# A change to a kernel

A Trainium2 kernel in raw Bass. Each change is traced through the code before it is run; then its result is given, and at the end why.

## The inputs

The reference program's inputs, by name, type and shape:

~~~text
x: float32 [12500, 128]
src: int32 [200000]
dst: int32 [200000]
edge_attr_4: float32 [200000, 4]
edge_weight: float32 [200000]
node_vec1: float32 [12500, 1]
L0_gnn_sc_ws: float32 [32, 32]
L0_gnn_sc_wv: float32 [32, 32]
L0_gnn_lin1_ws: float32 [32, 32]
L0_gnn_lin1_wv: float32 [32, 32]
L0_gnn_fc_w1: float32 [8, 64]
L0_gnn_fc_w2: float32 [64, 64]
L0_gnn_fc_w3: float32 [64, 128]
L0_gnn_lin2_ws: float32 [64, 32]
L0_gnn_lin2_wv: float32 [64, 32]
L0_gnn_alpha_w: float32 [64, 1]
~~~

## The kernel

This version passes the check below. Parts that the changes do not touch are left out, as marked.

~~~python
# ... lines 1 to 4 stand in the diff
F32 = mybir.dt.float32
I32 = mybir.dt.int32
ALU = mybir.AluOpType
ACT = mybir.ActivationFunctionType
AX_X = mybir.AxisListType.X
P = 128
NODES, DIM = 12500, 128
EDGES = 200000
MUL, RBF, HID = 32, 8, 64
CUTOFF = 6.0
EPS = 1e-5
TILES = 6
GROUP = TILES * P
SLOTS = 4
QUAD = SLOTS * GROUP
ITERS = EDGES // QUAD
assert EDGES - ITERS * QUAD <= GROUP
SEGS = 16
SEG = QUAD // SEGS
# ... lines 24 to 26 left out
GROUPS = (ITERS + 1) * SLOTS
OFFSET = [u * GROUP for u in range(SLOTS)]
PAIRS = TILES // 2
META = 5 * TILES
HALVES = 2
NEAR = P // HALVES
# ... lines 33 to 38 stand in the diff
REST = NBLK - STEPS * NB
# ... lines 40 to 45 stand in the diff
SPAN = 4 * CUTOFF
TINY = 2e-5 / SPAN
# ... lines 48 to 53 stand in the diff
def gnn_kernel(nc, x, src, dst, sh, dist, node_vec, sc_ws, sc_wv, lin1_ws, lin1_wv,
               fc_w1, fc_w2, fc_w3, lin2_ws, lin2_wv, alpha_w, out):
    lin_table = nc.dram_tensor("lin_table", [NODES, DIM], F32, kind="Internal").ap()
    near_table = nc.dram_tensor("near_table", [GROUPS * P], F32, kind="Internal").ap()
    key_table = nc.dram_tensor("key_table", [GROUPS * GROUP], F32, kind="Internal").ap()
    def node_rows(table, step):
        return table[bass.ds(step * (NB * P), NB * P), :].rearrange("(b p) d -> p b d", p=P)
    def rest_rows(table, j):
        lo = (STEPS * NB + j) * P
# ... lines 63 to 66 left out
    def padded(b):
        return (b * P + group_blocks()[b][1]) * GROUP > EDGES
    def window_steps(b):
# ... lines 70 to 79 stand in the diff
        agg = sb("agg", [P, (NBLK + 1) * COLS])
        skip = sb("skip", [P, NBLK * DIM])
        ident = sb("ident", [P, P])
        iota1 = sb("iota1", [P, P])
# ... lines 84 to 99 left out
        near_at = sb("near_at", [P, 1])
        win_at = sb("win_at", [P, 1])
        at_lo = sb("at_lo", [P, GROUPS])
        at_hi = sb("at_hi", [P, GROUPS])
# ... lines 104 to 110 stand in the diff
            def sem(name):
                return st.enter_context(nc.semaphore(name))
            XB, HB, OB = 6, 3, 3
            xq = s1("xq", [P, XB, NB, DIM])
# ... lines 115 to 168 left out
            CLEAR_POOL = AGG * 3 // 4
            PIECES = 16
# ... lines 171 to 173 left out
            with nc.Block() as block:
                @block.sync
                def _(sp):
# ... lines 177 to 189 left out
                    def weights():
# ... lines 191 to 200 left out
                        for m in range(3):
# ... lines 202 to 204 left out
                            lo = (1 + MUL, 0, MUL)[m]
# ... lines 206 to 218 left out
                    sp.dma_start(w_lin1[0:MUL, 0:MUL], lin1_ws).then_inc(w_lin1_in, 16)
                    for m in range(3):
                        lo = (m + 1) * MUL
                        sp.dma_start(w_lin1[MUL + m:DIM:3, lo:lo + MUL], lin1_wv).then_inc(w_lin1_in, 16)
                    load_x(3)
                    load_x(4)
# ... lines 225 to 232 stand in the diff
                    sp.wait_ge(weights_zeroed, 6)
                    for n in range(STEPS + 1):
                        if n + 2 + XB <= STEPS:
                            sp.wait_ge(h_ready, n + 3)
# ... lines 237 to 243 stand in the diff
                def _(pool):
                    def normalize(n):
                        pool.wait_ge(mean_ready, n + 1)
                        at_least(pool, transposed, n - 1)
# ... lines 248 to 461 left out
        with ExitStack() as st:
            def s2(name, shape, dt=F32):
                return sb(name, shape, dt, st)
            sems = []
            def sem(name):
# ... lines 467 to 476 stand in the diff
            back = s2("back", [P, 1])
            near_lo = s2("near_lo", [P, GB, HALVES])
            near_node_i = s2("near_node_i", [P, GB, NEAR * HALVES], I32)
            near_key = s2("near_key", [P, GB, NEAR * HALVES])
            near_sums = s2("near_sums", [P, 2, MSG + 1])
            far_hot = s2("far_hot", [P, SLOTS, P])
# ... lines 483 to 493 left out
            lin_sh = s2("lin_sh", [P, TILES, 3, MUL])
            dot = s2("dot", [P, TILES, MUL])
            lin_sh0 = s2("lin_sh0", [P, 2, TILES, DIM])
            w_s = s2("w_s", [P, TILES, MUL])
# ... lines 498 to 505 left out
            ps_meta = st.enter_context(nc.psum_tensor("ps_meta", [P, 512], F32))
            ps_k, ps_quot = ps_meta[:, SLOTS * META:SLOTS * META + SEG], ps_meta[:, 512 - SEG:]
            assert SLOTS * META + 2 * SEG <= 512
# ... lines 509 to 519 stand in the diff
            h1_done, h1_ready, h2_done, h2_ready = sem("h1_done"), sem("h1_ready"), sem("h2_done"), sem("h2_ready")
            w_ready, w_read, msg_ready, sums_ready = sem("w_ready"), sem("w_read"), sem("msg_ready"), sem("sums_ready")
            onehot_ready, lin_sh_ready, dot_ready = sem("onehot_ready"), sem("lin_sh_ready"), sem("dot_ready")
            lin_sh0_ready, w_s_ready, o00_ready, o10_ready = (
# ... lines 524 to 530 stand in the diff
                sem("x_landed"), sem("centered"), sem("rows_turned"), sem("hT_ready"), sem("sc_done"), sem("sc_scaled"), sem("skip_ready"))
            def w_part(i):
# ... lines 533 to 540 stand in the diff
                return ps_slot(u)[:, 4 * TILES:]
# ... lines 542 to 553 stand in the diff
            def skip_block(i, b):
                return STEPS * NB + b if isinstance(i, int) else i * NB + (b - NB)
            KEY_STEPS = HALVES
# ... lines 557 to 562 left out
            def spread_m(ap):
                return ap.unsqueeze(2).to_broadcast([P, TILES, 3, MUL])
            with nc.Fori(0, passes):
# ... lines 566 to 591 stand in the diff
                            sp.dma_start(near_table[b * P * P:(b * P + n) * P].rearrange("(g e) -> g e", e=P), near_key[0:n, b, :]).then_inc(near_out, 16)
                            sp.wait_ge(key_step, KEY_STEPS * (b + 1))
                            sp.dma_start(key_table[b * P * GROUP:(b * P + n) * GROUP].rearrange("(g e) -> g e", e=GROUP),
                                         key_all[0:n, b % 2, :]).then_inc(key_out[b], 16)
# ... lines 596 to 662 stand in the diff
                        def layer1(i, k):
                            i, k = i + k // UNITS, k % UNITS
# ... lines 665 to 668 left out
                            rows = slice(k * 4 * RBF, (k + 1) * 4 * RBF)
# ... lines 670 to 733 left out
                        def body(i, share=False, last=False):
                            for u in range(SLOTS):
                                if share and u == 1:
                                    turn_rows(i)
                                layer3(i, u + 1)
                                near_layer(i, u)
                                if u > 0:
                                    node_layer(i, u - 1)
                                elif not isinstance(i, int) or i > 0:
                                    node_layer(i - 1, SLOTS - 1)
                                if not last or u + 3 <= SLOTS:
                                    layer1(i, u + 3)
                                if not last or u + 2 <= SLOTS:
                                    layer2(i, u + 2)
                                segment_sum(i, u)
                                if share and u == 1:
                                    skip_layer(i)
# ... lines 751 to 756 left out
                        node_layer(ITERS - 1, SLOTS - 1)
                        near_layer(ITERS, 0)
                        segment_sum(ITERS, 0)
# ... lines 760 to 769 stand in the diff
                            act.wait_ge(sine_ready, i + 1)
                            act.activation(frac[:, 1, :], frac[:, 1, :], ACT.Square).then_inc(square_ready, 1)
                        def silu1(i, k):
# ... lines 773 to 775 left out
                            act.activation(h1[:, k % 2, :], ps_h1[:, 0:UNIT], ACT.Silu,
                                           scale=float(RBF ** -0.5)).then_inc(h1_ready, 1)
                        def silu2(i, k):
                            i, k = i + k // UNITS, k % UNITS
                            act.wait_ge(h2_done, i * UNITS + k + 1)
# ... lines 781 to 794 stand in the diff
                            act.wait_ge(near_ready, n + 1)
                            at_least(act, l2_ready, n - 1)
                            act.activation(near_sums[:, u % 2, :], ps_near[:, 0:MSG + 1], ACT.Copy).then_inc(near_copied, 1)
                        def copy_sums(i, u):
                            act.wait_ge(sums_ready, i * SLOTS + u + 1)
                            act.activation(sumT[:, u % 2, :], ps_sumT, ACT.Copy).then_inc(sumT_ready, 1)
# ... lines 801 to 805 left out
                        def copy_rows(i):
                            act.wait_ge(rows_turned, i + 1)
                            blk, rows = skip_rows(i)[-1]
                            act.activation(hT_in[:, 0:blk * P + rows], ps_skip[:, 0:blk * P + rows], ACT.Copy).then_inc(hT_ready, 1)
                        def scale_sc(i):
                            act.wait_ge(sc_done, i + 1)
                            for b, rows in skip_rows(i):
# ... lines 813 to 834 stand in the diff
                                if share and u == 2:
                                    scale_sc(i)
                                if not last or u + 3 <= SLOTS:
                                    silu1(i, u + 3)
                                if not last or u + 2 <= SLOTS:
                                    silu2(i, u + 2)
                                if share and u == 0:
# ... lines 842 to 854 stand in the diff
                    def _(dve):
                        def advance():
                            dve.tensor_scalar(near_at[:], near_at[:], float(NEAR), None, ALU.add).then_inc(state_step, 1)
# ... lines 858 to 881 left out
                        def keys(b):
                            n = group_blocks()[b][1]
                            part = near_key[0:n, b, :]
# ... lines 885 to 888 left out
                            dve.scalar_tensor_tensor(out=part, in0=near_node[0:n, b, :], scalar=win_lo[0:n, b:b + 1], in1=part,
                                                     op0=ALU.is_ge, op1=ALU.mult).then_inc(near_step, 1)
                            if b >= 2:
                                dve.wait_ge(key_out[b - 2], 16)
                            for half in range(HALVES):
                                cols = slice(half * HALF_GROUP, (half + 1) * HALF_GROUP)
# ... lines 895 to 906 stand in the diff
                        keys(0)
                        def fractions(i):
                            dve.wait_ge(far_step, 2 * i + 1)
                            dve.tensor_scalar(far[:], far[:], TINY, FAR, ALU.max, ALU.min).then_inc(far_step, 1)
                            dve.wait_ge(far_step, 2 * i + 2)
                            dve.tensor_scalar(ps_k, far[:], per_turn[:, 0:1], ROUND, ALU.mult, ALU.add).then_inc(k_ready, 1)
# ... lines 913 to 919 left out
                            dve.scalar_tensor_tensor(out=frac[:, 0, :], in0=far[:], scalar=per_turn[:, 0:1], in1=ps_k,
                                                     op0=ALU.mult, op1=ALU.subtract).then_inc(frac_ready, 1)
                        def basis(i):
                            dve.wait_ge(square_ready, i + 1)
                            dve.wait_ge(quot_ready, i + 1)
                            dve.scalar_tensor_tensor(out=ps_quot, in0=frac[:, 1, :], scalar=-1.0, in1=ps_quot,
                                                     op0=ALU.add, op1=ALU.mult).then_inc(cut_ready, 1)
# ... lines 927 to 947 stand in the diff
                                far = dve.memset(far_hot[NEAR:, u, :], 0.0)
                            far.then_inc(far_ready, 1)
                            at_least(dve, near_ready, n - 1)
                            dve.wait_ge(meta_ready, n + 1)
                            dve.tensor_tensor(onehot[:, u % 2, h], iota1[:, 0:NEAR].unsqueeze(1).to_broadcast([P, TILES, NEAR])[:, h],
# ... lines 953 to 959 stand in the diff
                            scaled = lin_sh0[:, u % 2]
                            dve.wait_ge(w_ready, n + 1)
                            dve.wait_ge(lin_sh0_ready, n + 1)
# ... lines 963 to 969 stand in the diff
                            if sooner:
                                accumulate(*sooner)
                            dve.wait_ge(w_s_ready, n + 1)
                            dve.tensor_tensor(o01[:, h], spread_m(w_s[:])[:, h], sh_vec(u)[:, h], ALU.mult).then_inc(msg_ready, 1)
                        def skip_sum(i):
                            dve.wait_ge(sc_scaled, i + 1)
                            if isinstance(i, int):
                                for b, rows in skip_rows(i):
                                    lo = skip_block(i, b) * DIM
                                    last = dve.tensor_tensor(skip[0:rows, lo:lo + DIM], rows_in[0:rows, b, :], x_in[0:rows, b, :], ALU.add)
                            else:
                                last = dve.tensor_tensor(skip[:, bass.ds(skip_block(i, 0) * DIM, NB * DIM)], rows_in[:].rearrange("p b d -> p (b d)"),
                                                         x_in[:].rearrange("p b d -> p (b d)"), ALU.add)
                            last.then_inc(skip_ready, 1)
                        def accumulate(i, u):
# ... lines 985 to 989 left out
                            for k, (part, added) in enumerate(((at_lo, lo_added), (at_hi, agg_ready))):
                                rows = agg[:, bass.ds(blk * COLS + k * COLS, COLS)]
# ... lines 992 to 1033 stand in the diff
                nc.sync.sem_clear(range(sems[0].num, sems[0].num + len(sems)))
                nc.all_engine_barrier()
        with ExitStack() as st:
            def s3(name, shape, dt=F32):
                return sb(name, shape, dt, st)
            def sem(name):
                return st.enter_context(nc.semaphore(name))
            BY_ACT = 3
            count = s3("count", [P, NBLK])
            inv = s3("inv", [P, NBLK])
            scale = s3("scale", [P, NBLK])
# ... lines 1045 to 1061 left out
            with nc.Block() as block:
# ... lines 1063 to 1072 left out
                def _(dve):
# ... lines 1074 to 1083 left out
                    for n in range(STEPS + 1):
                        for j in range(BY_ACT if n < STEPS else 0, blocks(n)):
                            blk, rows = n * NB + j, slice(0, P if n < STEPS else REST_ROWS[j])
                            for part in range(2):
                                last = dve.scalar_tensor_tensor(out=in_parts(result[rows, blk, :])[part], in0=by_parts(whole[rows, blk, 1:COUNT])[part],
# ... lines 1089 to 1130 left out
~~~

## The check

Each version is built for the chip and then run in the instruction-level simulator with its race detector on. The run must end, and the outputs must be finite and agree with the reference within bounds. A version can fail by a data race, a semaphore race, a deadlock, NaN or inf, wrong values, a read of memory that it has not written, or a refusal by the build. The simulator fills memory that was never written with NaN and refuses most reads of bytes that still belong to an earlier tile.

## Change 1, to the kernel above

~~~diff
--- before.py
+++ after.py
@@ -1,4 +1,5 @@
 from contextlib import ExitStack
+from dataclasses import dataclass
 import numpy as np
 import concourse.bass as bass
 from concourse import mybir
@@ -33,6 +34,10 @@
 HALF_GROUP = GROUP // HALVES
 assert HALF_GROUP == UNIT == PAIRS * P
 NO_NODE = 1 << 20
+RING = 3
+BURSTS = (52, 48, 28)
+BATCH = 26
+assert sum(BURSTS) == P
 NBLK = -(-NODES // P)
 NB = 4
 STEPS = NBLK // NB
@@ -40,6 +45,7 @@
 REST_ROWS = [min(P, NODES - (STEPS * NB + j) * P) for j in range(REST)]
 MSG = 8 * MUL
 assert REST == 2 and NB == 4
+assert STEPS % RING == 0 and (ITERS - 2 - STEPS) % RING == 0
 ALPHA, COUNT, COLS = 0, DIM + 1, DIM + 2
 LAST_ROWS = 112
 assert PAIRS * LAST_ROWS >= EDGES - ITERS * QUAD and EDGES - ITERS * QUAD <= HALF_GROUP
@@ -48,6 +54,21 @@
 FAR = 65536.0 / SPAN
 ROUND = 1.5 * 2 ** 23
 TURN = float(np.nextafter(np.float32(2 * np.pi), np.float32(0)))
+@dataclass(frozen=True)
+class Turn:
+    i: object
+    phase: int
+    full: object
+    def ahead(self, k):
+        steps = self.phase + k
+        return Turn(self.i + k, steps % RING, self.full + steps // RING)
+    def by_rows(self):
+        return self.phase == 0 and not (isinstance(self.i, int) and self.i == 0)
+def turn_of(i):
+    return Turn(i, i % RING, i // RING)
+def turn_in(t, first, k):
+    start = turn_of(first)
+    return Turn(RING * t + first, start.phase, t + start.full).ahead(k)
 def at_least(eng, sem, value):
     if not isinstance(value, int) or value > 0:
         eng.wait_ge(sem, value)
@@ -70,10 +91,12 @@
         return sum(8 if padded(k) else 7 for k in range(b))
     def blocks(n):
         return NB if n < STEPS else REST
-    def by_unit(ap):
-        return ap.rearrange("p (h j) -> p h j", h=HALVES)
-    def edges(i, u):
-        return bass.ds(i * QUAD + OFFSET[u], GROUP)
+    def edges(i):
+        return bass.ds(i * QUAD, QUAD)
+    def src_rows(i):
+        return src[edges(i)].rearrange("(u h p j) -> p (u h) j", u=SLOTS, h=HALVES, j=PAIRS)
+    def by_halves(ap):
+        return ap.rearrange("p u (h j) -> p (u h) j", h=HALVES)
     with ExitStack() as top:
         def sb(name, shape, dt=F32, ctx=top):
             return ctx.enter_context(nc.sbuf_tensor(name, shape, dt))
@@ -104,7 +127,7 @@
         blk_f = sb("blk_f", [1, GROUPS])
         blk_i = sb("blk_i", [1, GROUPS], I32)
         passes_i = sb("passes_i", [1, 1], I32)
-        src_ix = sb("src_ix", [P, SLOTS, TILES], I32)
+        src_ix = sb("src_ix", [P, RING, SLOTS, TILES], I32)
         with ExitStack() as st:
             def s1(name, shape, dt=F32):
                 return sb(name, shape, dt, st)
@@ -225,8 +248,7 @@
                     load_x(5)
                     for b, n in group_blocks():
                         sp.dma_start(dst_i[0:n, b, :], dst[b * P * GROUP:(b * P + n) * GROUP].rearrange("(g e) -> g e", e=GROUP)).then_inc(dst_in[b], 16)
-                    for u in range(SLOTS):
-                        sp.dma_start(by_unit(src_ix[:, u, :]), src[edges(0, u)].rearrange("(h p j) -> p h j", h=HALVES, j=PAIRS)).then_inc(first_src, 16)
+                    sp.dma_start(by_halves(src_ix[:, 0]), src_rows(0)).then_inc(first_src, 16)
                     for n in range(2):
                         sp.wait_ge(h_ready, n + 1)
                         load_x(n + XB)
@@ -237,7 +259,7 @@
                             load_x(n + 2 + XB)
                         load_weights(n)
                         store(n)
-                    sp.wait_ge(first_src, 16 * SLOTS)
+                    sp.wait_ge(first_src, 16)
                     for b in range(OB):
                         sp.wait_ge(lin_stored[b], 16 * (len(range(b, STEPS, OB)) + (REST if b == STEPS % OB else 0)))
                 @block.gpsimd
@@ -467,10 +489,12 @@
                 sems.append(st.enter_context(nc.semaphore(name)))
                 return sems[-1]
             key_all = s2("key_all", [P, 2, GROUP])
-            meta = s2("meta", [P, SLOTS, META])
-            near_at_node = s2("near_at_node", [P, SLOTS])
-            lin_g = s2("lin_g", [P, SLOTS, TILES, DIM])
-            dist_in = s2("dist_in", [P, SEG])
+            harm = s2("harm", [P, RING, SLOTS, 4 * TILES])
+            key_of = s2("key_of", [P, RING, SLOTS, TILES])
+            near_at_node = s2("near_at_node", [P, RING, SLOTS])
+            lin_g = s2("lin_g", [P, SLOTS * TILES + 1, DIM])
+            row_ix = s2("row_ix", [1, P], I32)
+            dist_in = s2("dist_in", [P, RING, SEG])
             far = s2("far", [P, SEG])
             turn_half = s2("turn_half", [P, SEG])
             wrap = s2("wrap", [P, 1])
@@ -509,11 +533,15 @@
             ps_l2 = ps_sums[:, MSG:MSG + COLS]
             key_step = sem("key_step")
             key_out = [sem(f"key_out{b}") for b in range(GB)]
-            src_in = [sem(f"src_in{u}") for u in range(SLOTS)]
-            key_in = [sem(f"key_in{u}") for u in range(SLOTS)]
-            harm_in = [sem(f"harm_in{u}") for u in range(SLOTS)]
+            src_in = [sem(f"src_in{c}") for c in range(RING)]
+            key_in = [sem(f"key_in{c}") for c in range(RING)]
+            harm_in = [sem(f"harm_in{c}") for c in range(RING)]
+            near_in = [sem(f"near_in{c}") for c in range(RING)]
+            dist_landed = [sem(f"dist_landed{c}") for c in range(RING)]
+            row_ix_in = sem("row_ix_in")
+            row_landed = [sem(f"row_landed{k}") for k in range(len(BURSTS))]
             gathered = [sem(f"gathered{u}") for u in range(SLOTS)]
-            dist_landed, far_step, blk_ready = sem("dist_landed"), sem("far_step"), sem("blk_ready")
+            far_step, blk_ready = sem("far_step"), sem("blk_ready")
             far_set = sem("far_set")
             square_ready, cut_ready, half_ready = sem("square_ready"), sem("cut_ready"), sem("half_ready")
             k_ready, frac_ready, sine_ready, rbf_ready = sem("k_ready"), sem("frac_ready"), sem("sine_ready"), sem("rbf_ready")
@@ -524,7 +552,6 @@
                 sem("lin_sh0_ready"), sem("w_s_ready"), sem("o00_ready"), sem("o10_ready"))
             lo_added, agg_ready, meta_ready = sem("lo_added"), sem("agg_ready"), sem("meta_ready")
             near_ready, near_copied, sumT_ready, l2_ready = sem("near_ready"), sem("near_copied"), sem("sumT_ready"), sem("l2_ready")
-            near_in = [sem(f"near_in{u}") for u in range(SLOTS)]
             recip_done, quot_ready = sem("recip_done"), sem("quot_ready")
             state_step, near_step, near_out, far_ready, harm_ready = sem("state_step"), sem("near_step"), sem("near_out"), sem("far_ready"), sem("harm_ready")
             x_landed, centered, rows_turned, hT_ready, sc_done, sc_scaled, skip_ready = (
@@ -533,8 +560,22 @@
                 return ps_w[:, 0:TILES * P].rearrange("p (t w c) -> p t w c", t=TILES, c=MUL)[:, :, i, :]
             def held(i):
                 return slice(0, TILES, HALVES) if isinstance(i, int) and i == ITERS else slice(0, TILES)
-            def landed(i):
-                return 16 * (TILES * ITERS + PAIRS) if isinstance(i, int) and i == ITERS else 16 * TILES * (i + 1)
+            def landed(s, u):
+                if isinstance(s.i, int) and s.i == ITERS:
+                    return 16 * (TILES * ITERS + PAIRS)
+                return 16 * (TILES * (s.i + 1) - (s.full if u == SLOTS - 1 else 0))
+            def wait_rows(eng, s, u):
+                eng.wait_ge(gathered[u], landed(s, u))
+                if u == SLOTS - 1 and s.by_rows():
+                    for k, rows in enumerate(BURSTS):
+                        eng.wait_ge(row_landed[k], 16 * rows * s.full)
+            def slot_tiles(s, u):
+                first = u * TILES + (1 if u == SLOTS - 1 and s.by_rows() else 0)
+                return lin_g[:, first:first + TILES]
+            def loads(s):
+                return 16 * (s.full + 1)
+            def src_loads(s):
+                return 16 * (s.full + (1 if s.phase else 0))
             def ps_slot(u):
                 return ps_meta[:, u * META:(u + 1) * META]
             def ps_key(u):
@@ -542,12 +583,12 @@
             def harm_col(t):
                 return 4 * (t % HALVES * PAIRS + t // HALVES)
             def sh_vec(u):
-                harm = ps_slot(u)[:, 0:4 * TILES].rearrange("p (t m) -> p t m", m=4)
-                return harm[:, :, 1:4].unsqueeze(3).to_broadcast([P, TILES, 3, MUL])
-            def lin_s(u):
-                return lin_g[:, u, :, 0:MUL]
-            def lin_v(u):
-                return lin_g[:, u, :, MUL:].rearrange("p t (m c) -> p t m c", m=3)
+                in_psum = ps_slot(u)[:, 0:4 * TILES].rearrange("p (t m) -> p t m", m=4)
+                return in_psum[:, :, 1:4].unsqueeze(3).to_broadcast([P, TILES, 3, MUL])
+            def lin_s(s, u):
+                return slot_tiles(s, u)[:, :, 0:MUL]
+            def lin_v(s, u):
+                return slot_tiles(s, u)[:, :, MUL:].rearrange("p t (m c) -> p t m c", m=3)
             REST_X = 16 * REST
             def skip_rows(i):
                 return [(b, REST_ROWS[b]) for b in range(REST)] if isinstance(i, int) else [(b, P) for b in range(NB)]
@@ -566,26 +607,39 @@
                 with nc.Block() as block:
                     @block.sync
                     def _(sp):
-                        def load_src(i, u):
-                            sp.dma_start(by_unit(src_ix[:, u, :]), src[edges(i, u)].rearrange("(h p j) -> p h j", h=HALVES, j=PAIRS)).then_inc(src_in[u], 16)
-                        def load_harm(i, u):
-                            sp.dma_start(by_unit(meta[:, u, 0:4 * TILES]), sh[edges(i, u), :].rearrange("(h p j) m -> p h (j m)", h=HALVES, j=PAIRS)).then_inc(harm_in[u], 16)
-                        def load_key(i, u):
-                            sp.dma_start(meta[:, u, 4 * TILES:], key_table[edges(i, u)].rearrange("(p t) -> p t", t=TILES)).then_inc(key_in[u], 16)
-                        def load_dist(i):
-                            part = dist[bass.ds(i * QUAD, QUAD)].rearrange("(s c) -> s c", c=SEG)
-                            sp.dma_start(dist_in[:], part.unsqueeze(1).to_broadcast([SEGS, RBF, SEG])).then_inc(dist_landed, 16)
-                        def load_near(i, u):
-                            sp.dma_start(near_at_node[:, u:u + 1], near_table[bass.ds((i * SLOTS + u) * P, P)].rearrange("(p o) -> p o", o=1)).then_inc(near_in[u], 16)
+                        def load_src(s):
+                            sp.dma_start(by_halves(src_ix[:, s.phase]), src_rows(s.i)).then_inc(src_in[s.phase], 16)
+                        def load_harm(s):
+                            sp.dma_start(harm[:, s.phase].rearrange("p u (h k) -> p (u h) k", h=HALVES),
+                                         sh[edges(s.i), :].rearrange("(u h p j) m -> p (u h) (j m)", u=SLOTS, h=HALVES, j=PAIRS)).then_inc(harm_in[s.phase], 16)
+                        def load_key(s):
+                            sp.dma_start(key_of[:, s.phase], key_table[edges(s.i)].rearrange("(u p t) -> p u t", u=SLOTS, t=TILES)).then_inc(key_in[s.phase], 16)
+                        def load_near(s):
+                            sp.dma_start(near_at_node[:, s.phase], near_table[bass.ds(s.i * (SLOTS * P), SLOTS * P)].rearrange("(u p) -> p u", p=P)).then_inc(near_in[s.phase], 16)
+                        def load_dist(s):
+                            part = dist[edges(s.i)].rearrange("(s c) -> s c", c=SEG)
+                            sp.dma_start(dist_in[:, s.phase], part.unsqueeze(1).to_broadcast([SEGS, RBF, SEG])).then_inc(dist_landed[s.phase], 16)
                         def load_rest():
                             for b, rows in skip_rows(0):
                                 sp.dma_start(x_in[0:rows, b], rest_rows(x, b)).then_inc(x_landed, 16)
                         def load_step(n):
                             sp.dma_start(x_in[:], node_rows(x, n)).then_inc(x_landed, 16)
-                        load_dist(0)
+                        def load_row_ix(s):
+                            last_tile = src[bass.ds(s.i * QUAD + (QUAD - HALF_GROUP), HALF_GROUP)].rearrange("(p j) -> j p", j=PAIRS)[PAIRS - 1:PAIRS, :]
+                            sp.dma_start(row_ix[:], last_tile).then_inc(row_ix_in, 16)
+                        def fetch_rows(k):
+                            first = sum(BURSTS[:k])
+                            for lo in range(first, first + BURSTS[k], BATCH):
+                                hi = min(lo + BATCH, first + BURSTS[k])
+                                _, nodes = nc.values_load_multi_w_load_instructions(
+                                    row_ix[0:1, lo:hi], engines=[mybir.EngineType.SP], min_val=0, max_val=NODES - 1,
+                                    skip_runtime_bounds_check_because="edges name nodes of the table")
+                                for p, node in zip(range(lo, hi), nodes):
+                                    sp.dma_start(lin_g[p:p + 1, SLOTS * TILES, :], lin_table[bass.ds(node, 1), :]).then_inc(row_landed[k], 16)
+                        load_dist(turn_of(0))
                         load_rest()
-                        for u in range(SLOTS):
-                            load_harm(0, u)
+                        load_harm(turn_of(0))
+                        load_src(turn_of(1))
                         def store_keys(b):
                             n = group_blocks()[b][1]
                             sp.wait_ge(near_step, NEAR_STEPS[b])
@@ -596,67 +650,84 @@
                         store_keys(0)
                         sp.wait_ge(near_out, 16)
                         sp.wait_ge(key_out[0], 16)
-                        for u in range(SLOTS):
-                            load_key(0, u)
-                            load_near(0, u)
+                        load_key(turn_of(0))
+                        load_near(turn_of(0))
+                        load_dist(turn_of(1))
+                        load_row_ix(turn_of(RING))
                         for b in range(1, GB):
                             store_keys(b)
                         sp.wait_ge(near_out, 16 * GB)
                         for b in range(1, GB):
                             sp.wait_ge(key_out[b], 16)
-                        sp.wait_ge(quot_ready, 1)
-                        load_dist(1)
-                        def body(i, share):
-                            for u in range(SLOTS):
-                                sp.wait_ge(gathered[u], 16 * TILES * (i + 1))
-                                load_src(i + 1, u)
-                                if u == 0:
-                                    sp.wait_ge(quot_ready, i + 2)
-                                    load_dist(i + 2)
-                                sp.wait_ge(msg_ready, i * SLOTS + u + 1)
-                                load_key(i + 1, u)
-                                load_near(i + 1, u)
-                                load_harm(i + 1, u)
-                                if u == 3 and share:
-                                    sp.wait_ge(skip_ready, i + 1)
-                                    load_step(i)
-                        body(0, share=True)
-                        with sp.Fori(1, STEPS) as i:
-                            body(i, share=True)
-                        with sp.Fori(STEPS, ITERS) as i:
-                            body(i, share=False)
-                        sp.wait_ge(gathered[0], landed(ITERS))
-                        for u in range(SLOTS):
-                            sp.wait_ge(src_in[u], 16 * ITERS)
-                            load_src(0, u)
-                        sp.wait_ge(dist_landed, 16 * (ITERS + 2))
-                        for u in range(SLOTS):
-                            sp.wait_ge(src_in[u], 16 * (ITERS + 1))
-                            sp.wait_ge(key_in[u], 16 * (ITERS + 1))
-                            sp.wait_ge(harm_in[u], 16 * (ITERS + 1))
-                            sp.wait_ge(near_in[u], 16 * (ITERS + 1))
+                        load_key(turn_of(1))
+                        load_near(turn_of(1))
+                        load_harm(turn_of(1))
+                        load_dist(turn_of(2))
+                        def body(s, share):
+                            at_least(sp, msg_ready, s.i * SLOTS)
+                            load_src(s.ahead(2))
+                            if share and not isinstance(s.i, int):
+                                sp.wait_ge(skip_ready, s.i)
+                                load_step(s.i - 1)
+                            sp.wait_ge(quot_ready, s.i + 1)
+                            load_dist(s.ahead(3))
+                            load_harm(s.ahead(2))
+                            load_key(s.ahead(2))
+                            load_near(s.ahead(2))
+                            if not isinstance(s.i, int):
+                                if s.phase == 1:
+                                    sp.wait_ge(row_ix_in, 16 * (s.full + 1))
+                                fetch_rows((s.phase - 1) % RING)
+                                if s.phase == 0:
+                                    load_row_ix(s.ahead(RING))
+                        body(turn_of(0), share=True)
+                        with sp.Fori(0, STEPS // RING) as t:
+                            for k in range(RING):
+                                body(turn_in(t, 1, k), share=True)
+                        with sp.Fori(0, (ITERS - 2 - STEPS) // RING) as t:
+                            for k in range(RING):
+                                body(turn_in(t, 1 + STEPS, k), share=False)
+                        sp.wait_ge(gathered[0], landed(turn_of(ITERS), 0))
+                        sp.wait_ge(gathered[SLOTS - 1], landed(turn_of(ITERS - 1), SLOTS - 1))
+                        sp.wait_ge(src_in[0], src_loads(turn_of(RING * (ITERS // RING))))
+                        load_src(turn_of(0))
+                        sp.wait_ge(row_ix_in, 16 * ((ITERS - 2) // RING + 1))
+                        for c in range(RING):
+                            last = turn_of(ITERS - (ITERS - c) % RING)
+                            sp.wait_ge(src_in[c], src_loads(last) + (0 if c else 16))
+                            sp.wait_ge(key_in[c], loads(last))
+                            sp.wait_ge(harm_in[c], loads(last))
+                            sp.wait_ge(near_in[c], loads(last))
+                            sp.wait_ge(dist_landed[c], loads(turn_of(ITERS + 1 - (ITERS + 1 - c) % RING)))
                         sp.wait_ge(x_landed, REST_X + 16 * STEPS)
                     @block.gpsimd
                     def _(pool):
-                        def gather(i, u, first=False):
+                        def gather(s, u, first=False):
                             if not first:
-                                pool.wait_ge(src_in[u], 16 * i)
-                                pool.wait_ge(w_s_ready, i * SLOTS + u - SLOTS + 1)
+                                if u == 0:
+                                    pool.wait_ge(src_in[s.phase], src_loads(s))
+                                pool.wait_ge(w_s_ready, s.i * SLOTS + u - SLOTS + 1)
                                 pool.nop(nofuse=True)
-                            rows = slice(0, LAST_ROWS if isinstance(i, int) and i == ITERS else P)
-                            for t in range(TILES)[held(i)]:
+                            rows = slice(0, LAST_ROWS if isinstance(s.i, int) and s.i == ITERS else P)
+                            tiles = range(TILES)[held(s.i)]
+                            if u == SLOTS - 1 and s.by_rows():
+                                tiles = tiles[:-1]
+                            for t in tiles:
                                 col = t % HALVES * PAIRS + t // HALVES
                                 pool.indirect_dma_start(
-                                    lin_g[rows, u, t, :], None, lin_table,
-                                    bass.IndirectOffsetOnAxis(ap=src_ix[rows, u, col:col + 1], axis=0)).then_inc(gathered[u], 16)
+                                    slot_tiles(s, u)[rows, t, :], None, lin_table,
+                                    bass.IndirectOffsetOnAxis(ap=src_ix[rows, s.phase, u, col:col + 1], axis=0)).then_inc(gathered[u], 16)
                         for u in range(SLOTS):
-                            gather(0, u, first=True)
-                        with pool.Fori(1, ITERS) as i:
-                            for u in range(SLOTS):
-                                gather(i, u)
-                        gather(ITERS, 0)
+                            gather(turn_of(0), u, first=True)
+                        with pool.Fori(0, (ITERS - 2) // RING) as t:
+                            for k in range(RING):
+                                for u in range(SLOTS):
+                                    gather(turn_in(t, 1, k), u)
                         for u in range(SLOTS):
-                            pool.wait_ge(gathered[u], landed(ITERS if u == 0 else ITERS - 1))
+                            gather(turn_of(ITERS - 1), u)
+                        gather(turn_of(ITERS), 0)
+                        for u in range(SLOTS):
+                            pool.wait_ge(gathered[u], landed(turn_of(ITERS if u == 0 else ITERS - 1), u))
                         pool.dma_reset()
                     @block.tensor
                     def _(pe):
@@ -760,10 +831,10 @@
                         node_layer(ITERS, 0)
                     @block.scalar
                     def _(act):
-                        def distances(i):
-                            act.wait_ge(dist_landed, 16 * (i + 1))
-                            at_least(act, quot_ready, i)
-                            act.activation(far[:], dist_in[:], ACT.Abs, scale=float(1 / SPAN)).then_inc(far_step, 1)
+                        def distances(s):
+                            act.wait_ge(dist_landed[s.phase], loads(s))
+                            at_least(act, quot_ready, s.i)
+                            act.activation(far[:], dist_in[:, s.phase], ACT.Abs, scale=float(1 / SPAN)).then_inc(far_step, 1)
                         def sines(i):
                             act.wait_ge(frac_ready, i + 1)
                             act.activation(frac[:], frac[:], ACT.Sin, scale=TURN).then_inc(sine_ready, 1)
@@ -781,14 +852,15 @@
                             at_least(act, w_ready, i * SLOTS - SLOTS + k + 1)
                             act.activation(h2[:, k, :], ps_h2[:, 0:UNIT], ACT.Silu,
                                            scale=float(HID ** -0.5)).then_inc(h2_ready, 1)
-                        def scale_lin(i, u):
-                            i, u = i + u // SLOTS, u % SLOTS
-                            n = i * SLOTS + u
-                            act.wait_ge(gathered[u], landed(i))
-                            act.wait_ge(harm_in[u], 16 * (i + 1))
+                        def scale_lin(s, u):
+                            s, u = s.ahead(u // SLOTS), u % SLOTS
+                            n = s.i * SLOTS + u
+                            wait_rows(act, s, u)
+                            act.wait_ge(harm_in[s.phase], loads(s))
                             at_least(act, w_s_ready, n - 1)
-                            for j in range(TILES)[held(i)]:
-                                last = act.activation(lin_sh0[:, u % 2, j, :], lin_g[:, u, j, :], ACT.Copy, scale=meta[:, u, harm_col(j):harm_col(j) + 1])
+                            for j in range(TILES)[held(s.i)]:
+                                last = act.activation(lin_sh0[:, u % 2, j, :], slot_tiles(s, u)[:, j, :], ACT.Copy,
+                                                      scale=harm[:, s.phase, u, harm_col(j):harm_col(j) + 1])
                             last.then_inc(lin_sh0_ready, 1)
                         def copy_near(i, u):
                             n = i * SLOTS + u
@@ -813,22 +885,23 @@
                                 last = act.activation(rows_in[0:rows, b, :], ps_skip[0:rows, b * P:(b + 1) * P], ACT.Copy,
                                                       scale=row_scale[0:rows, bass.ds(skip_block(i, b), 1)])
                             last.then_inc(sc_scaled, 1)
-                        distances(0)
+                        distances(turn_of(0))
                         sines(0)
                         silu1(0, 0)
                         silu1(0, 1)
                         silu2(0, 0)
                         silu1(0, 2)
                         silu2(0, 1)
-                        distances(1)
+                        distances(turn_of(1))
                         for u in range(2):
-                            scale_lin(0, u)
-                        def body(i, share=False, last=False):
+                            scale_lin(turn_of(0), u)
+                        def body(s, share=False, last=False):
+                            i = s.i
                             for u in range(SLOTS):
                                 if u == 0:
                                     sines(i + 1)
                                 if u == 1 and not last:
-                                    distances(i + 2)
+                                    distances(s.ahead(2))
                                 copy_near(i, u)
                                 if share and u == 1:
                                     copy_rows(i)
@@ -842,13 +915,15 @@
                                     center(i)
                                 copy_sums(i, u)
                                 if not last or u + 2 <= SLOTS:
-                                    scale_lin(i, u + 2)
-                        body(0, share=True)
-                        with act.Fori(1, STEPS + 1) as i:
-                            body(i, share=True)
-                        with act.Fori(STEPS + 1, ITERS - 1) as i:
-                            body(i)
-                        body(ITERS - 1, last=True)
+                                    scale_lin(s, u + 2)
+                        body(turn_of(0), share=True)
+                        with act.Fori(0, STEPS // RING) as t:
+                            for k in range(RING):
+                                body(turn_in(t, 1, k), share=True)
+                        with act.Fori(0, (ITERS - 2 - STEPS) // RING) as t:
+                            for k in range(RING):
+                                body(turn_in(t, 1 + STEPS, k))
+                        body(turn_of(ITERS - 1), last=True)
                         copy_near(ITERS, 0)
                         copy_sums(ITERS, 0)
                     @block.vector
@@ -895,12 +970,13 @@
                                 keys_of = key_all[0:n, b % 2, :].rearrange("g (e h) -> g h e", h=HALVES)[:, half, :]
                                 dve.tensor_scalar(keys_of, dst_f[0:n, b, cols], near_lo[0:n, b, half:half + 1], None,
                                                   ALU.subtract).then_inc(key_step, 1)
-                        def quotient(i):
+                        def quotient(s):
+                            i = s.i
                             at_least(dve, rbf_ready, i)
                             dve.wait_ge(far_step, 2 * i + 2)
                             dve.reciprocal(ps_quot, far[:]).then_inc(recip_done, 1)
                             dve.wait_ge(recip_done, i + 1)
-                            dve.scalar_tensor_tensor(out=ps_quot, in0=dist_in[:], scalar=CUTOFF, in1=ps_quot,
+                            dve.scalar_tensor_tensor(out=ps_quot, in0=dist_in[:, s.phase], scalar=CUTOFF, in1=ps_quot,
                                                      op0=ALU.is_le, op1=ALU.mult).then_inc(quot_ready, 1)
                         dve.memset(msg[:, :, :, MSG:], 1.0).then_inc(agg_ready, 1)
                         advance()
@@ -927,21 +1003,26 @@
                             at_least(dve, h1_done, i * UNITS)
                             dve.wait_ge(cut_ready, i + 1)
                             dve.tensor_tensor(rbf[:], frac[:, 0, :], ps_quot, ALU.mult).then_inc(rbf_ready, 1)
-                        def products(i, u):
-                            dve.wait_ge(harm_in[u], 16 * (i + 1))
-                            dve.wait_ge(key_in[u], 16 * (i + 1))
-                            dve.wait_ge(near_in[u], 16 * (i + 1))
+                        def products(s, u):
+                            s, u = s.ahead(u // SLOTS), u % SLOTS
+                            i = s.i
+                            if u == 0:
+                                dve.wait_ge(harm_in[s.phase], loads(s))
+                                dve.wait_ge(key_in[s.phase], loads(s))
+                                dve.wait_ge(near_in[s.phase], loads(s))
                             dve.tensor_copy(ps_slot(u)[:, 0:4 * TILES].rearrange("p (j h m) -> p j h m", j=PAIRS, h=HALVES),
-                                            meta[:, u, 0:4 * TILES].rearrange("p (h j m) -> p j h m", h=HALVES, j=PAIRS)).then_inc(harm_ready, 1)
-                            dve.tensor_copy(ps_key(u), meta[:, u, 4 * TILES:]).then_inc(meta_ready, 1)
-                            dve.wait_ge(gathered[u], landed(i))
+                                            harm[:, s.phase, u].rearrange("p (h j m) -> p j h m", h=HALVES, j=PAIRS)).then_inc(harm_ready, 1)
+                            dve.tensor_copy(ps_key(u), key_of[:, s.phase, u]).then_inc(meta_ready, 1)
+                            wait_rows(dve, s, u)
                             h = held(i)
                             dve.wait_ge(harm_ready, i * SLOTS + u + 1)
-                            dve.tensor_tensor(lin_sh[:, h], lin_v(u)[:, h], sh_vec(u)[:, h], ALU.mult).then_inc(lin_sh_ready, 1)
-                        def columns(i, u):
+                            dve.tensor_tensor(lin_sh[:, h], lin_v(s, u)[:, h], sh_vec(u)[:, h], ALU.mult).then_inc(lin_sh_ready, 1)
+                        def columns(s, u):
+                            s, u = s.ahead(u // SLOTS), u % SLOTS
+                            i = s.i
                             n = i * SLOTS + u
                             h = held(i)
-                            far = dve.tensor_scalar(far_hot[:, u, :], iota1[:], near_at_node[:, u:u + 1], None, ALU.is_equal)
+                            far = dve.tensor_scalar(far_hot[:, u, :], iota1[:], near_at_node[:, s.phase, u:u + 1], None, ALU.is_equal)
                             if isinstance(i, int) and i == ITERS:
                                 far.then_inc(far_set, 1)
                                 dve.wait_ge(far_set, 1)
@@ -953,7 +1034,9 @@
                                               ps_key(u).unsqueeze(2).to_broadcast([P, TILES, NEAR])[:, h], ALU.is_equal).then_inc(onehot_ready, 1)
                             dve.wait_ge(lin_sh_ready, n + 1)
                             dve.tensor_reduce(dot[:, h], lin_sh[:, h].rearrange("p t m c -> p t c m"), AX_X, ALU.add).then_inc(dot_ready, 1)
-                        def late(i, u, sooner=None):
+                        def late(s, u, sooner=None):
+                            s, u = s.ahead(u // SLOTS), u % SLOTS
+                            i = s.i
                             n = i * SLOTS + u
                             o00, o11, o01, o10 = message(u)
                             h = held(i)
@@ -963,7 +1046,7 @@
                             dve.tensor_tensor(o10[:, h], scaled[:, h, MUL:].rearrange("p t (m c) -> p t m c", m=3), spread_m(w_part(2))[:, h],
                                               ALU.mult).then_inc(o10_ready, 1)
                             dve.tensor_tensor(o00[:, h], scaled[:, h, 0:MUL], w_part(0)[:, h], ALU.mult).then_inc(o00_ready, 1)
-                            dve.tensor_tensor(w_s[:, h], w_part(1)[:, h], lin_s(u)[:, h], ALU.mult).then_inc(w_s_ready, 1)
+                            dve.tensor_tensor(w_s[:, h], w_part(1)[:, h], lin_s(s, u)[:, h], ALU.mult).then_inc(w_s_ready, 1)
                             dve.wait_ge(dot_ready, n + 1)
                             dve.scalar_tensor_tensor(out=o11[:, h], in0=dot[:, h], scalar=float(3 ** -0.5), in1=w_part(3)[:, h],
                                                      op0=ALU.mult, op1=ALU.mult).then_inc(w_read, 1)
@@ -992,42 +1075,45 @@
                                 dve.scalar_tensor_tensor(out=rows, in0=ps_l2, scalar=part[:, bass.ds(g, 1)],
                                                          in1=rows, op0=ALU.mult, op1=ALU.add).then_inc(added, 1)
                         fractions(0)
-                        quotient(0)
+                        quotient(turn_of(0))
                         basis(0)
                         for b in range(1, GB):
                             keys(b)
                         dve.wait_ge(blk_ready, 1)
-                        products(0, 0)
-                        columns(0, 0)
-                        late(0, 0)
+                        products(turn_of(0), 0)
+                        columns(turn_of(0), 0)
+                        late(turn_of(0), 0)
                         fractions(1)
-                        quotient(1)
-                        products(0, 1)
-                        columns(0, 1)
-                        def body(i, share=False, last=False):
+                        quotient(turn_of(1))
+                        products(turn_of(0), 1)
+                        columns(turn_of(0), 1)
+                        def body(s, share=False, last=False):
+                            i = s.i
                             for u in range(SLOTS):
                                 if u > 0:
                                     sooner = (i, u - 1)
                                 else:
                                     sooner = None if isinstance(i, int) and i == 0 else (i - 1, SLOTS - 1)
-                                late(i + (u + 1) // SLOTS, (u + 1) % SLOTS, sooner)
+                                late(s, u + 1, sooner)
                                 if u == 2 and share:
                                     skip_sum(i)
                                 if u == 2 and not last:
                                     fractions(i + 2)
                                 if not last or u < SLOTS - 1:
-                                    products(i + (u + 2) // SLOTS, (u + 2) % SLOTS)
-                                    columns(i + (u + 2) // SLOTS, (u + 2) % SLOTS)
+                                    products(s, u + 2)
+                                    columns(s, u + 2)
                                 if u == 0:
                                     basis(i + 1)
                                 if u == 3 and not last:
-                                    quotient(i + 2)
-                        body(0, share=True)
-                        with dve.Fori(1, STEPS + 1) as i:
-                            body(i, share=True)
-                        with dve.Fori(STEPS + 1, ITERS - 1) as i:
-                            body(i)
-                        body(ITERS - 1, last=True)
+                                    quotient(s.ahead(2))
+                        body(turn_of(0), share=True)
+                        with dve.Fori(0, STEPS // RING) as t:
+                            for k in range(RING):
+                                body(turn_in(t, 1, k), share=True)
+                        with dve.Fori(0, (ITERS - 2 - STEPS) // RING) as t:
+                            for k in range(RING):
+                                body(turn_in(t, 1 + STEPS, k))
+                        body(turn_of(ITERS - 1), last=True)
                         accumulate(ITERS - 1, SLOTS - 1)
                         accumulate(ITERS, 0)
                 assert [s.num for s in sems] == list(range(sems[0].num, sems[0].num + len(sems)))
~~~

### Trace

1. Hunks in order.
- Imports and constants: RING=3, BURSTS, BATCH=26, and a `Turn` record.
- `edges` covers a whole QUAD; `by_halves` replaces `by_unit`.
- `src_ix` gains a ring dimension, and phase one issues one `first_src` DMA instead of four.
- `meta` splits into `harm` and `key_of`; `near_at_node` and `dist_in` become rings.
- `lin_g` becomes 25 tiles; `row_ix` and the `row_ix_in`, `row_landed` semaphores are new.
- SP loads once per turn, and also fetches one tile per third turn row by row from register indices.
- Pool, ACT and DVE loops are regrouped by three; helpers take a `Turn`.

2. Constants and trips. QUAD=3072, ITERS=65, STEPS=24, SEG=192. STEPS%3=0 and (65-2-24)=39, 39%3=0. `turn_in(t,1,k)` gives i=3t+1+k: t=0 gives phases 1,2,0 with full 0,0,1; t=7 ends at 24. `turn_in(t,1+STEPS,k)` starts at 25 with phase 1, full 8, and ends at 63. ACT and DVE thus run 0, 1..24 shared, 25..63, 64, as before. Pool runs 0, 1..63, 64 and 65. No turn is lost or doubled.

3. New access patterns. `src_rows`: strides 768 for u and 384 for h merge as (u h); the target [P,4,6] merges to [P,8,3]. `harm`: target [P,8,12], source (u h) by contiguous (j m), again 12. `key_of`: [P,4,6] from "(u p t)". `near_at_node`: [P,4] from "(u p)". Shapes agree, and each value lands where the old per-slot load put it. `harm[:, s.phase, u, harm_col(j):harm_col(j) + 1]` picks m=0 as before and is a [P,1] scale for ACT.

4. Does the row tile name the right edges? The missing gather is t=5 of u=3, col = 1*3+2 = 5, so h=1, j=2. `load_row_ix` starts at QUAD-384, which is u=3, h=1, and takes row PAIRS-1=2 of "(p j) -> j p". This matches. For a by-rows turn `slot_tiles` begins at 19, so t=5 is tile 24, where `lin_g[p:p + 1, SLOTS * TILES, :]` writes. The gather drops t=5 with `tiles[:-1]` and writes 19..23.

5. Counts on `gathered[3]`: each turn adds 6, and turns 3,6,... add 5. `TILES * (s.i + 1) - s.full` for i=3 is 24-1=23, and the true count is 6+6+6+5=23. For i=64: 390-21=369, with 21 by-rows turns. The counts agree.

6. Counts on `row_landed`: bodies 1,2,3 fetch bursts 0,1,2 for turn 3; bodies 61,62,63 do so for turn 63. Each burst is fetched 21 times, and turn 63 has full=21, so `16 * rows * s.full` is the entire total. The largest value is 16*52*21=17472. Every wait asks for all increments issued so far, so no partial count can satisfy it: burst 0 for turn 6 is issued in body 4 after msg_ready 16, which follows the waits of turn 3.

7. Can tile 24 be overwritten while still read? In body 4, `at_least(sp, msg_ready, s.i * SLOTS)` waits for 16, so `late` of turn 3, slot 3 has finished. That `late` waits on `lin_sh0_ready` (the ACT reads) and `w_s_ready` (its own read), and `columns` waited on `lin_sh_ready`. All three readers are covered.

8. `row_ix`: loads are for turns 3,6,...,66, 22 in all. Phase 1 waits `16 * (s.full + 1)`: i=1 gives 16, i=4 gives 32, i=61 gives 336. The next load is issued in phase 0 after the final SP register reads, on the same sequencer whose DMAs already consumed those values. The end wait is 16*(63//3+1)=352=22*16.

9. Is the load for turn 66 out of bounds? It reads src elements 205440..205823, while the old code reached only 202751 of src. The old `load_dist(i + 2)` reached i=66, so dist up to 205823 was already read. `dst` is also sliced past 200000, so edge inputs are padded outside the printed lines. Whether src is padded as far as dist is not printed; a common padding is the natural reading. The values are never fetched, since turn 66 does not exist. This remains a residual risk.

10. Ring reuse. Body s loads turn s+2 into the phase of s-1, after msg_ready 4s, so every slot of s-1 is through: `src_ix` (its gathers landed before DVE and ACT could proceed), `harm`, `key_of` and `near_at_node` are all read. `dist_in` for s+3 reuses the phase of s after `quot_ready` s+1, the last reader of turn s; ACT's read comes earlier through `far_step`. For s=0 the wait is skipped, but phase 2 is fresh. No two loads on one ring semaphore are in flight together.

11. `src_loads`: phase 0 begins at turn 3 (turn 0 came by `first_src`), full=1 gives 16. Turns 1 and 2 give 16. At the end `src_in[0]` is 16*21, then the reload for the next pass makes 22*16, and the wait adds 16. Phases 1 and 2 end at 22 loads, matching full 21+1. Key, harm and near have 22 per phase. Dist: phase 0 ends with turn 66, 23 loads; the others 22. All end waits equal totals, so `sem_clear` finds nothing pending.

12. The reload of `src_ix[:, 0]` at the end: gather (64,3) waited `w_s_ready` 256, so turn 63's gathers are through, and SP waits for that gather's landing and gather (65,0). It is ordered.

13. Deadlock? SP body i needs msg_ready 4i, reached by DVE in body i-1 at u=2, and skip_ready i, set there too. DVE body i-1 then needs turn i's inputs, issued in SP body i-2 or earlier. Turn 3's slot 3 needs burst 2 from SP body 3, needing msg_ready 12; DVE reaches that before `products(3,3)` at u=1 of body 3. `load_step(s.i - 1)` covers 0..23, and `center(i)` needs only SP body i. No cycle appears.

14. Gather WAR: slot 3 of turn 3 uses 19..24 and turn 2 used 18..23; the wait on `w_s_ready` s*4+u-3 covers the latter. `wait_rows` precedes both the ACT and the first DVE read; `late` follows on the same engine.

15. Build: per-partition growth is about 3.7 KiB; the total cannot be formed. `values_load_multi_w_load_instructions` takes up to 26 SP registers per batch; the register limit is not stated in the Trainium skill. Removed names `meta` and `by_unit` might be used in left-out lines, which are not shown.

16. Weighing: no printed line shows a fault. The riskiest new access is the row write to tile 24, closed by the msg_ready wait and `row_landed` totals. Residual risks are the unused turn-66 index load, register pressure and space. The forecast is that the version will pass.

Verdict before the run: it passes the check (chance of passing: 77 in 100).

### Result

The version was refused by the build.

~~~text
ValueError: Your last dimension for near_table ap.ap=[[1, 128], [128, 4]] isn't contiguous! This results in O(n) DMAs for 1 element each. Fix or silence with `dma_start(..., allow_slow_non_contiguous=True)` or `with nc.allow_non_contiguous_dma(reason=...)`, which add [1, 1] padding
  line 1215, in kernel: gnn_kernel(nc, *args)
  line 608, in gnn_kernel: @block.sync
  line 654, in _: load_near(turn_of(0))
  line 618, in load_near: sp.dma_start(near_at_node[:, s.phase], near_table[bass.ds(s.i * (SLOTS * P), SLOTS * P)].rearrange("(u p) -> p u", p=P)).then_inc(near_in[s.phase], 16)
~~~

## Trying a fix

The message refuses `load_near(turn_of(0))`: the source view of `near_table` is `[[1, 128], [128, 4]]`. `edges` of one turn in `near_table` are SLOTS runs of P elements; "(u p) -> p u" puts `u` last, so its 4 elements lie 128 apart and each becomes its own transfer. The change set this off by replacing four per-slot `[P, 1]` loads with one transposing load. Steps 3's shape and value checks did not cover the last stride. A repair can read each contiguous run of P into its slot's column, and then count four increments of 16 per turn in both waits on `near_in`. The same slip stands in `load_row_ix`: "(p j) -> j p" leaves 128 elements at stride PAIRS = 3. There the whole contiguous half group can be loaded, and every third index picked when SP reads its registers. `key_of`, `harm`, `src_ix` and `dist_in` keep a contiguous last dimension.

~~~diff
--- before.py
+++ after.py
@@ -494,5 +494,5 @@
             near_at_node = s2("near_at_node", [P, RING, SLOTS])
             lin_g = s2("lin_g", [P, SLOTS * TILES + 1, DIM])
-            row_ix = s2("row_ix", [1, P], I32)
+            row_ix = s2("row_ix", [1, HALF_GROUP], I32)
             dist_in = s2("dist_in", [P, RING, SEG])
             far = s2("far", [P, SEG])
@@ -616,5 +616,6 @@
                             sp.dma_start(key_of[:, s.phase], key_table[edges(s.i)].rearrange("(u p t) -> p u t", u=SLOTS, t=TILES)).then_inc(key_in[s.phase], 16)
                         def load_near(s):
-                            sp.dma_start(near_at_node[:, s.phase], near_table[bass.ds(s.i * (SLOTS * P), SLOTS * P)].rearrange("(u p) -> p u", p=P)).then_inc(near_in[s.phase], 16)
+                            for u in range(SLOTS):
+                                sp.dma_start(near_at_node[:, s.phase, u:u + 1], near_table[bass.ds((s.i * SLOTS + u) * P, P)].rearrange("(p o) -> p o", o=1)).then_inc(near_in[s.phase], 16)
                         def load_dist(s):
                             part = dist[edges(s.i)].rearrange("(s c) -> s c", c=SEG)
@@ -626,6 +627,6 @@
                             sp.dma_start(x_in[:], node_rows(x, n)).then_inc(x_landed, 16)
                         def load_row_ix(s):
-                            last_tile = src[bass.ds(s.i * QUAD + (QUAD - HALF_GROUP), HALF_GROUP)].rearrange("(p j) -> j p", j=PAIRS)[PAIRS - 1:PAIRS, :]
-                            sp.dma_start(row_ix[:], last_tile).then_inc(row_ix_in, 16)
+                            last_half = src[bass.ds(s.i * QUAD + (QUAD - HALF_GROUP), HALF_GROUP)].rearrange("(o e) -> o e", o=1)
+                            sp.dma_start(row_ix[:], last_half).then_inc(row_ix_in, 16)
                         def fetch_rows(k):
                             first = sum(BURSTS[:k])
@@ -633,5 +634,5 @@
                                 hi = min(lo + BATCH, first + BURSTS[k])
                                 _, nodes = nc.values_load_multi_w_load_instructions(
-                                    row_ix[0:1, lo:hi], engines=[mybir.EngineType.SP], min_val=0, max_val=NODES - 1,
+                                    row_ix[0:1, PAIRS * lo + PAIRS - 1:PAIRS * hi:PAIRS], engines=[mybir.EngineType.SP], min_val=0, max_val=NODES - 1,
                                     skip_runtime_bounds_check_because="edges name nodes of the table")
                                 for p, node in zip(range(lo, hi), nodes):
@@ -698,5 +699,5 @@
                             sp.wait_ge(key_in[c], loads(last))
                             sp.wait_ge(harm_in[c], loads(last))
-                            sp.wait_ge(near_in[c], loads(last))
+                            sp.wait_ge(near_in[c], SLOTS * loads(last))
                             sp.wait_ge(dist_landed[c], loads(turn_of(ITERS + 1 - (ITERS + 1 - c) % RING)))
                         sp.wait_ge(x_landed, REST_X + 16 * STEPS)
@@ -1010,5 +1011,5 @@
                                 dve.wait_ge(harm_in[s.phase], loads(s))
                                 dve.wait_ge(key_in[s.phase], loads(s))
-                                dve.wait_ge(near_in[s.phase], loads(s))
+                                dve.wait_ge(near_in[s.phase], SLOTS * loads(s))
                             dve.tensor_copy(ps_slot(u)[:, 0:4 * TILES].rearrange("p (j h m) -> p j h m", j=PAIRS, h=HALVES),
                                             harm[:, s.phase, u].rearrange("p (h j m) -> p j h m", h=HALVES, j=PAIRS)).then_inc(harm_ready, 1)
~~~

Both sources now end in contiguous runs. Each phase of `near_in` reaches 64 times its loads, at most 64 * 22 = 1408, and both waits ask for the full total. The slice picks elements 3p + 2, hence the same nodes as before. `row_ix` grows by 1024 bytes in a space total that cannot be formed. The main new risk is a register load that refuses a stepped source; the index load for turn 66, the register limit and the left-out lines remain, since the build stopped early. Chance of passing: 57 in 100.

The patched version ran through, but was refused by a rule of the check.

~~~text
negative_wait: it waits on a semaphore against a negative constant, or a register that may be negative, for which a chip waits for ever: leave such a wait out: ['Activation_tmp_4925', 'Activation_tmp_5080', 'Activation_tmp_5235', 'Activation_tmp_5407', 'Activation_tmp_5520', 'Activation_tmp_5633', 'DVE_tmp_6213', 'DVE_tmp_6495', 'DVE_tmp_6777', 'DVE_tmp_7097
loaded_wait: it waits on a semaphore against a value that is loaded from memory and that nothing bounds; a chip waits for ever on a negative one: load it with value_load(min_val=, max_val=), which asserts them, or wait against max(value, 0): ['Activation_tmp_4925', 'Activation_tmp_5080', 'Activation_tmp_5235', 'Activation_tmp_5407', 'Activation_tmp_5520', 'Activation_tmp_5633', 'DVE_tmp_6213', 'DVE_tmp_6495', 'DVE_tmp_6777', 'DVE_tmp_7097
~~~

### A second try, on top of the first

The first fault is gone: both reshaped loads build, the stepped register read is accepted, and the kernel ran through. A fault that the refusal hid now shows. The list is cut inside the DVE names, but its six Activation waits, 155 apart three times and then 113, match one wait in each unrolled body of the two ACT loops; the DVE names also stand one per body. `wait_rows` for slot 3 is such a wait on both engines: `landed` returns `16 * (TILES * (s.i + 1) - s.full)`, the only wait value that subtracts one loop value from another. Its true value is never negative, yet with registers on both sides nothing shows a bound, likely also why it is called loaded. A repair can give the same count by sums alone. With `s.i = RING * s.full + s.phase`, it is 17 * full + 6 * (phase + 1).

~~~diff
--- before.py
+++ after.py
@@ -564,5 +564,7 @@
                 if isinstance(s.i, int) and s.i == ITERS:
                     return 16 * (TILES * ITERS + PAIRS)
-                return 16 * (TILES * (s.i + 1) - (s.full if u == SLOTS - 1 else 0))
+                if u == SLOTS - 1:
+                    return 16 * ((TILES * RING - 1) * s.full + TILES * (s.phase + 1))
+                return 16 * (TILES * (s.i + 1))
             def wait_rows(eng, s, u):
                 eng.wait_ge(gathered[u], landed(s, u))
~~~

The new value has only non-negative terms: a loop index counted from 0, a constant and positive factors. It keeps every count: turn 1 gives 12 gathers, turn 3 gives 23, turn 64 gives 357 + 12 = 369, as before. Slots 0 to 2 keep their form, which the visible names do not point to. The remaining risk is that the rule names another wait in the part of the list that is cut, or that the identification by spacing is wrong. Chance of passing: 86 in 100.

The patched version passed the check.

The run confirms both repairs together: the reshaped sources, the stepped register read and a `landed` without subtraction pass; the patched version was not run on a chip. The last patch only quiets the check: `landed` has the same value as before, which was never negative, so the program waits for the same counts. No run tested the `row_ix` hunk alone. The first patch removes the build's refusal but gives up the single `near_at_node` load per turn, and loads 384 indices where 128 serve. "Both sources now end in contiguous runs" spares transfers for `row_ix` only: the `near_table` load fills one element per partition, so it still moves one element at a time, 4 * 128 per turn, as the refused view would have. "155 apart three times and then 113" is false: the gaps are 155, 155, 172, 113, 113.

## Why change 1 failed

The builder refuses a source whose last dimension has several elements and a step above 1, unless told to allow it; the first message states this. The Trainium skill's DMA page gives the cost, one descriptor per element. The kernel before the change was protected by loading one slot at a time: its `"(p o) -> p o", o=1` names P adjacent elements.

The second rule comes from the second message: a wait may not take a negative constant, a register that may be negative, or a value loaded from memory that nothing bounds. Before the change, `landed` added and multiplied only; the change subtracted `s.full`, and the last diff, which replaces only that expression, passes.

On a chip. The build refuses this version, so no program exists and nothing reaches a chip.

The trace in hindsight. Step 3 holds in its shapes and values, but left out the deciding question. It examined exactly this operand, "`near_at_node`: [P,4] from "(u p)"", and closed on "Shapes agree". It compared counts and destinations but never wrote the source's steps. Doing so separates the refused load from `load_key`, whose "(u p t) -> p u t" ends in step 1.

Step 4 made the same omission: it confirmed which edges row 2 of "(p j) -> j p" names, without noting that they lie 3 elements apart in `src`.

Step 5 holds in its counts, but it checked only values. It did not ask whether the difference of two loop values in a wait could be bounded from below by the check.

Step 15 limited build risks to space, registers and removed names, so DMA layout was never put as a build question. Its concerns about space and registers did not become failures.

Step 9 let an unprinted padding of `src` stand as "the natural reading". The patched version still calls `load_row_ix(s.ahead(RING))` and passed, so that concern did not become a failure.

To carry over. When per-slot DMA loads are merged into one by a rearranged DRAM view, write out the step and count of each dimension of that view: in raw Bass a last dimension of more than one element whose step is above 1 is refused by this builder unless the call, or a context around it, allows it. Where a wait's count depends on loop values, see that the check can bound it from below: a sum of non-negative terms is one way, and the message names `max(value, 0)` as another for a loaded value. Subtracting a constant is not refused in itself: the wait on `s.i * SLOTS + u - SLOTS + 1` passes.
